# Splitting the scale, bound, power and low-half elementwise operations on GpSimd and the Vector engine into narrower column pieces

A Trainium2 kernel in raw Bass, reviewed for correctness before it was run.

## The reference

~~~python
import numpy as np
import jax
import jax.numpy as jnp
def _softmax(x, axis=-1):
    return jax.nn.softmax(x, axis=axis)
def _gelu(x):
    return jax.nn.gelu(x, approximate=True)
def _silu(x):
    return jax.nn.silu(x)
def _sigmoid(x):
    return jax.nn.sigmoid(x)
def _layernorm(x, axis=-1, eps=1e-05):
    m = jnp.mean(x, axis=axis, keepdims=True)
    v = jnp.var(x, axis=axis, keepdims=True)
    return (x - m) / jnp.sqrt(v + eps)
def _scatter_add(tgt, idx, src, axis=0):
    return tgt.at[idx].add(src)
def _segment_sum(src, seg, n):
    return jax.ops.segment_sum(src, seg, n)
kernel_name = 'mk_seq_postln_d1_jaxref_r8_14a54f'
def setup_inputs(seed: int=0):
    np.random.seed(seed)
    _w = jnp.asarray
    def _L0_attn_setup():
        import jax, jax.numpy as jnp
        import numpy as np
        HIDDEN = 512
        NUM_HEADS = 32
        NUM_KV_HEADS = 8
        HEAD_DIM = 128
        key = jax.random.key(seed)
        k0, k1, k2, k3, k4 = jax.random.split(key, 5)
        B, S = (1, 256)
        s = 0.02
        return {'hidden_states': jax.random.normal(k0, (B, S, HIDDEN), dtype=jnp.float32), 'Wq': jax.random.normal(k1, (HIDDEN, NUM_HEADS * HEAD_DIM), dtype=jnp.float32) * s, 'Wk': jax.random.normal(k2, (HIDDEN, NUM_KV_HEADS * HEAD_DIM), dtype=jnp.float32) * s, 'Wv': jax.random.normal(k3, (HIDDEN, NUM_KV_HEADS * HEAD_DIM), dtype=jnp.float32) * s, 'Wo': jax.random.normal(k4, (NUM_HEADS * HEAD_DIM, HIDDEN), dtype=jnp.float32) * s}
    _L0_attn_in = _L0_attn_setup()
    def _L0_ffn_setup():
        import jax, jax.numpy as jnp
        import numpy as np
        def sparsemax(z):
            E = z.shape[-1]
            z_sorted = -jnp.sort(-z, axis=-1)
            z_cum = jnp.cumsum(z_sorted, axis=-1)
            k = jnp.arange(1, E + 1, dtype=z.dtype)
            support = 1.0 + k * z_sorted > z_cum
            k_z = jnp.sum(support, axis=-1, keepdims=True)
            tau_sum = jnp.take_along_axis(z_cum, k_z.astype(jnp.int32) - 1, axis=-1)
            tau = (tau_sum - 1.0) / k_z.astype(z.dtype)
            return jnp.maximum(z - tau, 0.0)
        key = jax.random.key(seed)
        ks = jax.random.split(key, 6)
        B, S, D_IN, D_OUT, E, R = (8, 256, 512, 512, 8, 16)
        x = jax.random.normal(ks[0], (B, S, D_IN), dtype=jnp.float32)
        W_base = jax.random.normal(ks[1], (D_OUT, D_IN), dtype=jnp.float32) * D_IN ** (-0.5)
        b_base = jax.random.normal(ks[2], (D_OUT,), dtype=jnp.float32) * 0.01
        W_router = jax.random.normal(ks[3], (E, D_IN), dtype=jnp.float32) * D_IN ** (-0.5)
        b_router = jnp.zeros((E,), dtype=jnp.float32)
        lora_A = jax.random.normal(ks[4], (E, D_IN, R), dtype=jnp.float32) * D_IN ** (-0.5)
        lora_B = jnp.zeros((E, R, D_OUT), dtype=jnp.float32)
        return {'x': x, 'W_base': W_base, 'b_base': b_base, 'W_router': W_router, 'b_router': b_router, 'lora_A': lora_A, 'lora_B': lora_B}
    _L0_ffn_in = _L0_ffn_setup()
    _d = {'L0_attn_hidden_states': _L0_attn_in['hidden_states'], 'L0_attn_Wq': _L0_attn_in['Wq'], 'L0_attn_Wk': _L0_attn_in['Wk'], 'L0_attn_Wv': _L0_attn_in['Wv'], 'L0_attn_Wo': _L0_attn_in['Wo'], 'L0_ffn_W_base': _L0_ffn_in['W_base'], 'L0_ffn_b_base': _L0_ffn_in['b_base'], 'L0_ffn_W_router': _L0_ffn_in['W_router'], 'L0_ffn_b_router': _L0_ffn_in['b_router'], 'L0_ffn_lora_A': _L0_ffn_in['lora_A'], 'L0_ffn_lora_B': _L0_ffn_in['lora_B']}
    _x0 = _d['L0_attn_hidden_states']
    _d['L0_attn_hidden_states'] = jax.random.normal(jax.random.fold_in(jax.random.key(seed), 1), (2, 512, 512), dtype=_x0.dtype)
    del _x0
    return _d
def reference(L0_attn_hidden_states, L0_attn_Wq, L0_attn_Wk, L0_attn_Wv, L0_attn_Wo, L0_ffn_W_base, L0_ffn_b_base, L0_ffn_W_router, L0_ffn_b_router, L0_ffn_lora_A, L0_ffn_lora_B):
    def _L0_attn_ref(hidden_states, Wq, Wk, Wv, Wo):
        import jax, jax.numpy as jnp
        import numpy as np
        HIDDEN = 512
        NUM_HEADS = 32
        NUM_KV_HEADS = 8
        HEAD_DIM = 128
        B, S, _ = hidden_states.shape
        n_rep = NUM_HEADS // NUM_KV_HEADS
        q = (hidden_states @ Wq).reshape(B, S, NUM_HEADS, HEAD_DIM).transpose(0, 2, 1, 3)
        k = (hidden_states @ Wk).reshape(B, S, NUM_KV_HEADS, HEAD_DIM).transpose(0, 2, 1, 3)
        v = (hidden_states @ Wv).reshape(B, S, NUM_KV_HEADS, HEAD_DIM).transpose(0, 2, 1, 3)
        k = jnp.repeat(k, n_rep, axis=1)
        v = jnp.repeat(v, n_rep, axis=1)
        scale = HEAD_DIM ** (-0.5)
        scores = jnp.einsum('bhqd,bhkd->bhqk', q, k) * scale
        causal = jnp.tril(jnp.ones((S, S), dtype=bool))
        scores = jnp.where(causal[None, None], scores, jnp.float32(-jnp.inf))
        probs = jax.nn.softmax(scores, axis=-1)
        out = jnp.einsum('bhqk,bhkd->bhqd', probs, v)
        out = out.transpose(0, 2, 1, 3).reshape(B, S, NUM_HEADS * HEAD_DIM)
        return out @ Wo
    def _L0_ffn_ref(x, W_base, b_base, W_router, b_router, lora_A, lora_B):
        import jax, jax.numpy as jnp
        import numpy as np
        def sparsemax(z):
            E = z.shape[-1]
            z_sorted = -jnp.sort(-z, axis=-1)
            z_cum = jnp.cumsum(z_sorted, axis=-1)
            k = jnp.arange(1, E + 1, dtype=z.dtype)
            support = 1.0 + k * z_sorted > z_cum
            k_z = jnp.sum(support, axis=-1, keepdims=True)
            tau_sum = jnp.take_along_axis(z_cum, k_z.astype(jnp.int32) - 1, axis=-1)
            tau = (tau_sum - 1.0) / k_z.astype(z.dtype)
            return jnp.maximum(z - tau, 0.0)
        base_out = jnp.einsum('bsd,od->bso', x, W_base) + b_base
        logits = jnp.einsum('bsd,ed->bse', x, W_router) + b_router
        weights = sparsemax(logits)
        h = jnp.einsum('bsd,edr->bser', x, lora_A)
        expert_out = jnp.einsum('bser,bse,ero->bso', h, weights, lora_B)
        return base_out + expert_out
    x = L0_attn_hidden_states
    x = _layernorm(x + _L0_attn_ref(x, L0_attn_Wq, L0_attn_Wk, L0_attn_Wv, L0_attn_Wo), axis=-1)
    x = _layernorm(x + _L0_ffn_ref(x, L0_ffn_W_base, L0_ffn_b_base, L0_ffn_W_router, L0_ffn_b_router, L0_ffn_lora_A, L0_ffn_lora_B), axis=-1)
    return x
_drawn_inputs = setup_inputs
def setup_inputs(seed=0):
    import zlib
    import numpy as np
    out = dict(_drawn_inputs(seed))
    spreads = {'L0_ffn_b_router': (0.0, 0.525), 'L0_ffn_lora_B': (0.0, 0.1)}
    factors = {'L0_attn_Wq': 4.558, 'L0_attn_Wk': 4.49, 'L0_ffn_b_base': 8.0}
    for name, (base, spread) in spreads.items():
        noise = np.random.default_rng([zlib.crc32(name.encode()), seed]).standard_normal(out[name].shape)
        drawn = base * np.exp(spread * noise) if base else spread * noise
        out[name] = jnp.asarray(drawn.astype(out[name].dtype))
    for name, factor in factors.items():
        out[name] = (out[name] * factor).astype(out[name].dtype)
    return out
~~~

## The kernel before

This version passed the check below.

Parts that the change does not touch are left out, as marked.

~~~python
import numpy as np
import concourse.bass as bass
from concourse import mybir
from contextlib import ExitStack
G, B, NI, HG, C = 8, 2, 4, 4, 4
NU, NT = G * B, G * B * NI
SCALE = 128.0 ** -0.5
EPS = 1e-5
NV = 16
TWO15 = 32768.0
DOWN = 2.0 ** -24
BIG = 3.0e38
def v_slot(p, tt):
    return (8 * p + tt) % NV
def new_values(n):
    return [(n + 1) // 2] if n % 2 and (n + 1) // 2 < G // 2 else []
def reads(name, key):
    if name == "S":
        return [("K_lo", key[0] // NI)] + [("Q_lo", key[0] // NI, h) for h in range(HG)]
    if name == "PV":
        u = key[0] // NI
        return [("Vp_lo", u // B // 2, 4 * (u % B) + key[1])]
# ... lines 23 to 66 left out
FIRST_STEPS = (
# ... lines 68 to 94 left out
NEXT_STEPS = (
# ... lines 96 to 143 left out
LAST_STEPS = (
# ... lines 145 to 179 left out
FIRST = [("K", 0), ("Q", 0, 0), ("Q", 0, 1), ("Q", 0, 2), ("Q", 0, 3)]
# ... lines 181 to 188 left out
PIECES = ("wk", "x", "wq", "wv", "wo", "wra", "wb", "lb")
STAGES = {"A": [("x", 0), ("k", 0)], "B": [("q", 0)], "C": [("x", 1), ("v", 0)], "D": [("o", 0)]}
# ... lines 191 to 193 left out
FIRST_SCALES = {"A": [(0, "k")], "B": [(0, "q")], "C": [(1, "k"), (1, "q")]}
COLUMN = {x: c for c, x in enumerate(x for stage in STAGES.values() for x in stage)}
STAGE = {x: stage for stage, found in STAGES.items() for x in found}
NSC = len(COLUMN)
def columns(stage):
    return COLUMN[STAGES[stage][0]], COLUMN[STAGES[stage][-1]] + 1
ON_DVE = [("wq", 0, 0), ("wq", 0, 1), ("wv", 0, 0), ("wv", 0, 1), ("x", 0, 1), ("x", 0, 3), ("x", 1, 1), ("x", 1, 2)]
# ... lines 201 to 215 left out
def post_ln_block(nc, xT_d, x_d, wq_d, wk_d, wv_d, wo_d, wb_d, wra_d, lb_d, bb_d, br_d, out_d):
    f32, f32r, f16, bf16, i32 = mybir.dt.float32, mybir.dt.float32r, mybir.dt.float16, mybir.dt.bfloat16, mybir.dt.int32
    ALU, ACT = mybir.AluOpType, mybir.ActivationFunctionType
    ctx = ExitStack()
    with ctx:
        def sb(name, shape, dt=f32):
            return ctx.enter_context(nc.sbuf_tensor(name, shape, dt))
# ... lines 223 to 263 left out
        bank = [ctx.enter_context(nc.psum_tensor(f"bank{n}", [128, 512], f32)) for n in range(8)]
# ... lines 265 to 269 left out
        with ExitStack() as early:
            wq = early.enter_context(nc.sbuf_tensor("wq", [128, 2, 2, HG, 512], f16))
            wv = early.enter_context(nc.sbuf_tensor("wv", [128, 2, 1024], f16))
            wo = [early.enter_context(nc.sbuf_tensor("wo_even", [128, 2, HG, 512], f16))]
# ... lines 274 to 293 left out
        def count(kind, *key, by=1):
            if kind not in sems:
                sems[kind], number[kind], unit[kind] = ctx.enter_context(nc.semaphore(f"s_{kind}")), {}, by
# ... lines 297 to 381 left out
        for step in order:
# ... lines 383 to 410 left out
            elif name == "fin":
                give("A", ("base", key[0]), "ln2_dve" if key[0] == 7 else "ln2_act", key[0])
            elif name == "R":
                take("S", *step)
# ... lines 415 to 437 left out
        def halves(name, key):
# ... lines 439 to 446 left out
            if name == "wo":
                return [wo[key[0] % 2][:, s, key[1], :] for s in range(2)]
            return wra if name == "wra" else wb[key[0]] if name == "wb" else lb
        def scale_for(name, key):
            if name in ("wra", "wb", "lb"):
                return None
            of = (name[-1], key[0])
            c = COLUMN[of]
            return scale_of[:, c:c + 1], STAGE[of]
        def raw_of(name, key, blocks=False):
            at = raw_slot(name, *key)
            r = extra[:, at - 11, :] if at > 10 else raw[:, 512 * at:512 * at + (544 if name == "wra" else 512)]
            parts = {"wk": C, "wq": C, "wv": 2, "wra": C}.get(name)
            return r.rearrange("p (c n) -> p c n", c=parts) if parts and blocks else r
        def group(t, b):
            return 15 - (4 * (t % NI) + b), 32 * (4 * (t % NI) + b + 1)
# ... lines 463 to 466 left out
        def turned_of(t, j, s):
            w = 128 * (t % NI + 1)
            two = 2 * (t % 2)
            x = pT16[:, two:two + 2, 0:4 * w].rearrange("p a (s h n) -> p a s h n", s=2, h=2)
            c = t % NI - j
            return x[:, :, s, :, c * 128:(c + 1) * 128]
        def most_pieces(kind, n, m=None):
            if kind == "x":
                return [("x", n, c) for c in (range(C) if m is None else ((0, 1), (2,), (3,))[m])]
            if kind == "k":
                return [("wk", n)]
            return [("w" + kind, n, h) for h in range(2 if kind == "v" else HG)]
        def most_input(*of):
            at, to = (raw_slot(*most_pieces(*of)[m]) for m in (0, -1))
            return extra[:, at - 11:to - 10, :].rearrange("p a n -> p (a n)") if at > 10 else raw[:, 512 * at:512 * (to + 1)]
        def score_scale(t):
            u = t // NI
            return back_of[:, u // B, u % B:u % B + 1]
        def product_scale(*step):
            m = 2 * step[1] + "KQ".index(step[0])
            return first_scale[:, m:m + 1] if step in FIRST else DOWN
        def scales_back(g, x):
            return done("backs", ("ov" if x == 2 else "qk", g) if g else "BCD"[x])
        def groups(x):
            return x[:, :].rearrange("p (g n) -> p g n", n=32)
# ... lines 492 to 495 left out
        def _(eng):
            sp_ = Seen(eng)
            for name, *key in order:
                key = tuple(key)
                if name == "fetch":
                    if not on_act_queue(key):
                        for piece in before[key]:
                            sp_.wait_ge(*piece_done(*piece))
                            for step in first_readers(*piece):
                                sp_.wait_ge(*done(*step))
                        eng.dma_start(raw_of(key[0], key[1:], True), source(key[0], key[1:])).then_inc(sems[f"raw{pieces[key]}"], 16)
                elif name == "rows":
                    eng.dma_start(bb[:, :], bb_d.rearrange("(a n) -> a n", a=1).to_broadcast([128, 512])).then_inc(sems["bb"], 16)
                    eng.dma_start(br[:, :], br_d.rearrange("(a n) -> a n", a=1).to_broadcast([128, 8])).then_inc(sems["br"], 16)
                    eng.dma_start(y[:, :, :], x_d.rearrange("(k p) n -> p k n", p=128)).then_inc(sems["rows"], 16)
                elif name == "rest":
                    t, q = key
                    cols = 512 * (t % NI + 1)
                    sp_.wait_ge(*done("zeros", t, q))
                    sp_.wait_ge(*done("p_lo", t, q))
                    if t >= 2:
                        sp_.wait_ge(*done("PV", t - 2))
                    else:
                        for b in range(B):
                            for c in range(C):
# ... lines 521 to 523 left out
                    eng.dma_start_transpose(
                        pT16[:, 2 * (t % 2) + q, 0:cols].rearrange("p (c n) -> p c n", n=128),
                        p16[:, q, 0:cols]).then_inc(sems[f"turned{q}"], 16)
                elif name == "fin":
                    k, = key
                    sp_.wait_ge(*done("ln2_dve" if k == 7 else "ln2_act", k))
                    eng.dma_start(out_d[k * 128:(k + 1) * 128, :], y[:, k, :]).then_inc(sems["out"], 16)
            eng.wait_ge(sems["out"], 16 * 8)
        @block.gpsimd
        def _(eng):
            pool = Seen(eng)
            for name, *key in order:
                key = tuple(key)
                if name == "consts":
                    eng.memset(mask[:, :], 0.0).then_inc(sems["mask0"], 1)
                    eng.memset(ident[:, :], 0.0).then_inc(sems["ident0"], 1)
                    pool.wait_ge(*done("ident0"))
                    eng.affine_select(out=ident[:, :], in_=ident[:, :], compare_op=ALU.not_equal, fill=1.0,
                                      base=0, pattern=[[-1, 128]], channel_multiplier=1).then_inc(sems["ident"], 1)
                    eng.memset(ident16[:, :], 0.0).then_inc(sems["ident16_0"], 1)
                    pool.wait_ge(*done("ident16_0"))
                    eng.affine_select(out=ident16[:, :], in_=ident16[:, :], compare_op=ALU.not_equal, fill=1.0,
                                      base=0, pattern=[[-1, 128]], channel_multiplier=1).then_inc(sems["ident16"], 1)
                    eng.memset(mhalf[:, :], -0.5).then_inc(sems["mhalf"], 1)
                    eng.memset(ones8[:, :], 1.0).then_inc(sems["ones8"], 1)
                    for m in range(8):
                        made = eng.memset(ik[:, m:m + 1], 1.0 / (m + 1))
                    made.then_inc(sems["ik"], 1)
                    pool.wait_ge(*done("mask0"))
                    pool.wait_ge(*done("ident16"))
                    pool.wait_ge(*done("ik"))
                    for h in range(HG):
                        own = mask[32 * h:32 * (h + 1), 0:32]
                        made = eng.affine_select(out=own, in_=own, compare_op=ALU.is_ge, fill=-BIG, base=0, pattern=[[-1, 32]],
                                                 channel_multiplier=1)
                    made.then_inc(sems["mask"], 1)
                    pool.wait_ge(*done("mask"))
                elif name in PIECES and not on_dve(name, key):
                    hi, lo = halves(name, key)
                    scale = scale_for(name, key)
                    if name == "wb":
                        pool.wait_ge(*fetched("wb", *key))
                        diagonal = raw_of(name, key)[:, 128 * key[0]:128 * (key[0] + 1)]
                        eng.tensor_tensor(out=diagonal, in0=diagonal, in1=ident[:, :], op=ALU.add).then_inc(sems["with_one"], 1)
                    pool.wait_ge(*done("hi", name, *key))
                    if scale:
                        for step in first_readers(name, *key):
                            pool.wait_ge(*done(*step))
                        pool.wait_ge(*done("scales", scale[1]))
                        eng.tensor_scalar(raw_of(name, key), raw_of(name, key), scale[0], None,
                                          ALU.mult).then_inc(sems["scaled"], 1)
                        pool.wait_ge(*done("scaled", name, *key))
                    eng.tensor_tensor(out=lo, in0=raw_of(name, key), in1=hi if scale else hi.bitcast(f32),
                                      op=ALU.subtract).then_inc(sems["lo_pool"], 1)
                elif name == "norm":
                    t, q = key
                    w = 128 * (t % NI + 1)
                    if t:
                        pool.wait_ge(*done(f"turned{q}", t - 1))
                    both = p16[:, q, 0:4 * w].rearrange("p (s m n) -> p s m n", s=2, m=2)
                    for m in range(2 - q):
                        made = eng.memset(both[:, :, m, 0:96 - 32 * (2 * q + m)], 0.0)
                    made.then_inc(sems["zeros"], 1)
                elif name == "st1":
                    k, = key
                    n = k % 4
                    pool.wait_ge(*done("st1_mv", k))
                    eng.tensor_scalar(vs[:, n:n + 1], mv[:, n, 1:2], EPS, None, ALU.add).then_inc(sems["st1_var"], 1)
                    pool.wait_ge(*done("st1_var", k))
                    pool.wait_ge(*done("mhalf"))
                    eng.tensor_tensor(out=rstd[:, n:n + 1], in0=vs[:, n:n + 1], in1=mhalf[:, :],
                                      op=ALU.pow).then_inc(sems["st1"], 1)
                elif name == "st2" or name == "F" and key[0] < 5:
                    k, = key
                    n = k % 4
                    pool.wait_ge(*done("st2_mv", k))
                    eng.tensor_scalar(vs[:, 4 + n:5 + n], mv[:, 4 + n, 1:2], EPS, None, ALU.add).then_inc(sems["st2_var"], 1)
                    pool.wait_ge(*done("st2_var", k))
                    eng.tensor_tensor(out=rstd[:, 4 + n:5 + n], in0=vs[:, 4 + n:5 + n], in1=mhalf[:, :],
                                      op=ALU.pow).then_inc(sems["st2"], 1)
                    if k < 7:
                        pool.wait_ge(*done("st2", k))
                        eng.tensor_scalar(nmr[:, n:n + 1], mv[:, 4 + n, 0:1], -1.0, rstd[:, 4 + n:5 + n], ALU.mult,
                                          ALU.mult).then_inc(sems["nmr"], 1)
        @block.scalar
        def _(eng):
            act = Seen(eng)
            for name, *key in order:
                key = tuple(key)
                if name in PIECES:
                    hi, lo = halves(name, key)
                    scale = scale_for(name, key)
                    act.wait_ge(*fetched(name, *key))
                    if name == "wk" and key[0] >= 2:
# ... lines 618 to 626 left out
                    elif name == "wb":
                        act.wait_ge(*done("with_one", *key))
                        for h in range(HG):
                            act.wait_ge(*done("Q", NU - 1, h))
                    if scale:
                        act.wait_ge(*done("scales", scale[1]))
                        made = eng.activation(hi, raw_of(name, key), ACT.Copy, scale=scale[0])
                    else:
                        made = eng.activation(hi, raw_of(name, key), ACT.Copy)
                    made.then_inc(sems["hi"], 1)
                elif name == "table":
                    act.wait_ge(*done("mhalf"))
                    eng.activation(warm[:, :], mhalf[:, :], ACT.Exp).then_inc(sems["table"], 1)
                elif name == "fetch" and on_act_queue(key):
                    eng.dma_start(raw_of(key[0], key[1:], True), source(key[0], key[1:])).then_inc(sems[f"raw{pieces[key]}"], 16)
                elif name == "bias":
                    act.wait_ge(*done("bb"))
                    eng.activation(bb64[:, :], bb[:, :], ACT.Copy, scale=1 / 64).then_inc(sems["bb64_hi"], 1)
                elif name == "K_hi":
                    u, = key
# ... lines 647 to 649 left out
                    if ("K", *key) in FIRST:
                        act.wait_ge(*done("first_scale", u, "k"))
                    eng.activation(kT[:, u % 2, 0, :], psum("K", u)[:, :], ACT.Copy, scale=product_scale("K", u)).then_inc(sems["kT_hi"], 1)
                elif name == "Q_hi":
                    u, h = key
# ... lines 655 to 657 left out
                    if ("Q", *key) in FIRST:
                        act.wait_ge(*done("first_scale", u, "q"))
                    eng.activation(qT[:, u % 2, 0, :, h, :], groups(psum("Q", u, h)), ACT.Copy, scale=product_scale("Q", u, h)).then_inc(sems["qT_hi"], 1)
                elif name == "Vp_hi":
                    p, tt = key
                    act.wait_ge(*done("Vp", p, tt))
                    old = 8 * p + tt - NV
                    if old >= 0:
                        act.wait_ge(*done("PV", 4 * (2 * (2 * (old // 8) + 1) + old % 8 // 4) + 3))
                    eng.activation(v16[:, 0, v_slot(p, tt), :], psum("Vp", p, tt)[:, 0:256], ACT.Copy, scale=DOWN).then_inc(sems["v_hi"], 1)
                elif name == "exp":
                    t, h = key
                    w = group(t, h)[1]
                    k = 4 * (t % 2) + h
                    act.wait_ge(*done("max", t, h))
                    eng.activation(pr[:, t % 2, h, 0:w], pr[:, t % 2, h, 0:w], ACT.Exp, bias=mx[:, k:k + 1], scale=-1.0,
                                   accum_out=rs[:, k:k + 1]).then_inc(sems["exp"], 1)
                elif name == "norm":
                    t, q = key
                    act.wait_ge(*done("ri", t, q))
                    if t:
                        act.wait_ge(*done(f"turned{q}", t - 1))
                    for h in (2 * q, 2 * q + 1):
                        k = 4 * (t % 2) + h
                        eng.activation(halves_of_probs(t, h)[0], pr[:, t % 2, h, 0:group(t, h)[1]], ACT.Copy,
                                       scale=ri[:, 1, k:k + 1]).then_inc(sems["p_hi"], 1)
                elif name == "O_hi":
                    t, = key
                    act.wait_ge(*done("PV", t))
                    if t >= 2:
                        act.wait_ge(*done("W", t - 2))
                    eng.activation(oT[:, t % 2, 0, :], psum("PV", t)[:, :], ACT.Copy, scale=1 / TWO15).then_inc(sems["oT_hi"], 1)
                elif name == "zt":
                    k, = key
# ... lines 692 to 707 left out
                elif name == "fin" and key[0] < 7:
# ... lines 709 to 711 left out
                    eng.activation(y[:, k, :], psum("base", k)[:, :], ACT.Identity, bias=nmr[:, n:n + 1],
                                   scale=rstd[:, 4 + n:5 + n]).then_inc(sems["ln2_act"], 1)
        @block.vector
        def _(eng):
            dve = Seen(eng)
            for name, *key in order:
                key = tuple(key)
                if name in PIECES and on_dve(name, key):
                    hi, lo = halves(name, key)
                    scale = scale_for(name, key)
                    dve.wait_ge(*done("scales", scale[1]))
                    dve.wait_ge(*done("hi", name, *key))
                    eng.scalar_tensor_tensor(out=lo, in0=raw_of(name, key), scalar=scale[0], in1=hi, op0=ALU.mult,
                                             op1=ALU.subtract).then_inc(sems["lo_dve"], 1)
                elif name == "K_lo":
                    dve.wait_ge(*done("kT_hi", *key))
                    u, = key
                    eng.scalar_tensor_tensor(out=kT[:, u % 2, 1, :], in0=psum("K", u)[:, :], scalar=product_scale("K", u), in1=kT[:, u % 2, 0, :],
                                             op0=ALU.mult, op1=ALU.subtract).then_inc(sems["kT_lo"], 1)
                elif name == "Q_lo":
                    u, h = key
                    dve.wait_ge(*done("qT_hi", u, h))
                    eng.scalar_tensor_tensor(out=qT[:, u % 2, 1, :, h, :], in0=groups(psum("Q", u, h)), scalar=product_scale("Q", u, h),
                                             in1=qT[:, u % 2, 0, :, h, :], op0=ALU.mult, op1=ALU.subtract).then_inc(sems["qT_lo"], 1)
                elif name == "Vp_lo":
                    p, tt = key
                    s = v_slot(p, tt)
                    dve.wait_ge(*done("v_hi", p, tt))
                    eng.scalar_tensor_tensor(
                        out=v16[:, 1, s, :], in0=psum("Vp", p, tt)[:, 0:256], scalar=DOWN,
                        in1=v16[:, 0, s, :], op0=ALU.mult, op1=ALU.subtract).then_inc(sems["v_lo"], 1)
                elif name == "bias":
                    dve.wait_ge(*done("bb64_hi"))
                    low = bb64[64:128, :]
                    eng.scalar_tensor_tensor(out=low, in0=bb[64:128, :], scalar=1 / 64, in1=low.bitcast(f32), op0=ALU.mult,
                                             op1=ALU.subtract).then_inc(sems["bb64_lo"], 1)
                    dve.wait_ge(*done("ident"))
                    eng.tensor_scalar(ones_r[:, :], ident[:, :], 0.0, 1.0, ALU.mult, ALU.add).then_inc(sems["ones_r"], 1)
                elif name == "most":
                    for piece in most_pieces(*key):
                        dve.wait_ge(*done(f"raw{pieces[piece]}", *piece))
                    to = xmax[:, key[2]:key[2] + 1] if len(key) > 2 else rowmax[:, COLUMN[key]:COLUMN[key] + 1]
                    eng.tensor_reduce(out=to, in_=most_input(*key), axis=mybir.AxisListType.X, op=ALU.max,
                                      apply_absolute_value=True).then_inc(sems["most"], 1)
                elif name == "bits":
                    stage, = key
                    c0, c1 = columns(stage)
                    if stage == "A":
                        for m in range(3):
                            dve.wait_ge(*done("most", "x", 0, m))
                        eng.tensor_reduce(out=rowmax[:, c0:c0 + 1], in_=xmax[:, :], axis=mybir.AxisListType.X,
                                          op=ALU.max).then_inc(sems["most"], 1)
                    for of in STAGES[stage]:
                        dve.wait_ge(*done("most", *of))
                    eng.tensor_scalar(bound[:, c0:c1], rowmax[:, c0:c1], 2.0 ** -40, None, ALU.max).then_inc(sems["bound"], 1)
                    dve.wait_ge(*done("bound", stage))
                    eng.tensor_scalar(rowpower[:, c0:c1].bitcast(i32), bound[:, c0:c1].bitcast(i32), 0x7f800000, None,
                                      ALU.bitwise_and).then_inc(sems["rowpower"], 1)
                elif name == "factor":
                    stage, = key
                    c0, c1 = columns(stage)
                    dve.wait_ge(*done("turn", stage))
                    eng.tensor_reduce(out=power[:, c0:c1], in_=psum("turn", stage)[:, 0:128 * (c1 - c0)].rearrange("p (a n) -> p a n", n=128),
                                      axis=mybir.AxisListType.X, op=ALU.max).then_inc(sems["power"], 1)
                    dve.wait_ge(*done("power", stage))
                    eng.tensor_scalar(scale_of[:, c0:c1].bitcast(i32), power[:, c0:c1].bitcast(i32), -1.0, float(268 << 23),
                                      ALU.mult, ALU.add).then_inc(sems["scales"], 1)
                    p = {of: power[:, c:c + 1] for of, c in COLUMN.items()}
                    for kind, b in STAGES[stage]:
                        if kind == "x":
                            eng.tensor_scalar(xpower[:, b:b + 1], p[kind, b], 2.0 ** -18, None, ALU.mult)
                            eng.tensor_scalar(xpower2[:, b:b + 1], p[kind, b], p[kind, b], -SCALE * 2.0 ** -8, ALU.mult,
                                              ALU.mult).then_inc(sems["xpower"], 1)
                            dve.wait_ge(*done("xpower", b))
                    for u, of in FIRST_SCALES.get(stage, ()):
                        m = 2 * u + "kq".index(of)
                        dve.wait_ge(*done("scales", STAGE["x", u]))
                        dve.wait_ge(*done("scales", STAGE[of, 0]))
                        eng.tensor_scalar(first_scale[:, m:m + 1], scale_of[:, COLUMN["x", u]:COLUMN["x", u] + 1],
                                          scale_of[:, COLUMN[of, 0]:COLUMN[of, 0] + 1], DOWN, ALU.mult,
                                          ALU.mult).then_inc(sems["first_scale"], 1)
                    if stage in ("B", "C"):
                        b = "BC".index(stage)
                        out, x, one, two = back_of[:, 0, b:b + 1], xpower2[:, b:b + 1], ("q", 0), ("k", 0)
                    elif stage == "D":
                        out, x, one, two = back_of[:, 0, 2:4], xpower[:, :], ("v", 0), ("o", 0)
                    elif stage != "A":
                        n = stage[1]
                        out, x = (back_of[:, n, 0:2], xpower2[:, :]) if stage[0] == "qk" else (back_of[:, n, 2:4], xpower[:, :])
                        one, two = (("q", n), ("k", n)) if stage[0] == "qk" else (("v", n // 2), ("o", n))
                    if stage != "A":
                        for b in ("BC".index(stage),) if stage in ("B", "C") else range(B):
                            dve.wait_ge(*done("xpower", b))
                        dve.wait_ge(*done("power", STAGE[one]))
                        dve.wait_ge(*done("power", STAGE[two]))
                        eng.tensor_scalar(out, x, p[one], p[two], ALU.mult, ALU.mult).then_inc(sems["backs"], 1)
                elif name == "S":
                    t, h = key
                    w = group(t, h)[1]
                    k = 4 * (t % 2) + h
                    dve.wait_ge(*done("mask"))
                    if t > 1:
                        dve.wait_ge(*done("p_lo", t - 2, h // 2))
                    dve.wait_ge(*scales_back(t // NI // B, t // NI % B))
                    dve.wait_ge(*done("S", t, h))
                    eng.tensor_tensor_reduce(
                        out=pr[:, t % 2, h, 0:w], in0=psum("S", t, h)[:, 0:w], in1=mask[:, 0:w], scale=score_scale(t), scalar=BIG,
                        op0=ALU.add, op1=ALU.min, accum_out=mx[:, k:k + 1]).then_inc(sems["max"], 1)
                elif name == "inv":
                    t, q = key
                    k = 4 * (t % 2) + 2 * q
                    for h in (2 * q, 2 * q + 1):
                        dve.wait_ge(*done("exp", t, h))
                    eng.reciprocal(ri[:, 0, k:k + 2], rs[:, k:k + 2]).then_inc(sems["ri0"], 1)
                    dve.wait_ge(*done("ri0", t, q))
                    eng.tensor_scalar(ri[:, 1, k:k + 2], ri[:, 0, k:k + 2], TWO15, None, ALU.mult).then_inc(sems["ri"], 1)
                elif name == "rest":
                    t, q = key
                    dve.wait_ge(*done("ri", t, q))
                    for h in (2 * q, 2 * q + 1):
                        k = 4 * (t % 2) + h
                        hi, lo = halves_of_probs(t, h)
                        dve.wait_ge(*done("p_hi", t, h))
                        made = eng.scalar_tensor_tensor(out=lo, in0=pr[:, t % 2, h, 0:group(t, h)[1]], scalar=ri[:, 1, k:k + 1], in1=hi,
                                                        op0=ALU.mult, op1=ALU.subtract)
                    made.then_inc(sems["p_lo"], 1)
                elif name == "O_lo":
                    t, = key
                    dve.wait_ge(*done("oT_hi", t))
                    eng.scalar_tensor_tensor(
                        out=oT[:, t % 2, 1, :], in0=psum("PV", t)[:, :], scalar=1 / TWO15, in1=oT[:, t % 2, 0, :],
                        op0=ALU.mult, op1=ALU.subtract).then_inc(sems["oT_lo"], 1)
                elif name == "W" and key[1] == HG - 1:
                    t = key[0]
                    u, i = divmod(t, NI)
                    g, b = divmod(u, B)
                    k = 4 * b + i
                    dve.wait_ge(*(done("y", t - 8) if g else done("rows")))
                    dve.wait_ge(*scales_back(g, 2))
                    dve.wait_ge(*done("W", t))
                    eng.scalar_tensor_tensor(out=y[:, k, :], in0=psum("W", t)[:, :], scalar=back_of[:, g, 2 + b:3 + b], in1=y[:, k, :],
                                             op0=ALU.mult, op1=ALU.add).then_inc(sems["y"], 1)
                elif name == "st1":
                    k, = key
                    n = k % 4
                    dve.wait_ge(*done("y", 4 * (2 * (G - 1) + k // 4) + k % 4))
                    eng.bn_stats(st[:, n, :], y[:, k, :]).then_inc(sems["st1_bn"], 1)
                    dve.wait_ge(*done("st1_bn", k))
                    eng.bn_aggr(mv[:, n, :], st[:, n, :]).then_inc(sems["st1_mv"], 1)
                elif name == "ln1":
                    k, = key
                    n = k % 4
                    dve.wait_ge(*done("st1", k))
                    eng.tensor_scalar(y[:, k, :], y[:, k, :], mv[:, n, 0:1], rstd[:, n:n + 1], ALU.subtract,
                                      ALU.mult).then_inc(sems["ln1"], 1)
                elif name == "zt":
                    k, = key
                    dve.wait_ge(*done("zT_hi", k))
                    eng.tensor_tensor(out=zT[1][:, k % 2, :], in0=psum("zt", k)[:, :], in1=zT[0][:, k % 2, :].bitcast(f32),
                                      op=ALU.subtract).then_inc(sems["zT_lo"], 1)
                elif name == "sp":
                    k, = key
# ... lines 874 to 877 left out
                    eng.tensor_tensor(out=rl[:, q, :], in0=psum("R", k)[:, 0:136], in1=rl[:, q, :],
                                      op=ALU.add).then_inc(sems["ra"], 1)
                    dve.wait_ge(*done("br"))
                    dve.wait_ge(*done("ra", k))
                    eng.tensor_tensor(out=lg, in0=rl[:, q, 0:8], in1=br[:, :], op=ALU.add).then_inc(sems["sp0"], 1)
                    dve.wait_ge(*done("sp0", k))
                    eng.max(so, lg).then_inc(sems["sp1"], 1)
                    dve.wait_ge(*done("ones8"))
                    dve.wait_ge(*done("sp1", k))
                    eng.tensor_tensor_scan(cu, ones8[:, :], so, -1.0, ALU.mult, ALU.add).then_inc(sems["sp2"], 1)
                    dve.wait_ge(*done("ik"))
                    dve.wait_ge(*done("sp2", k))
                    eng.tensor_tensor_reduce(out=fk, in0=cu, in1=ik[:, :], scale=1.0, scalar=-BIG, op0=ALU.mult,
                                             op1=ALU.max, accum_out=tau).then_inc(sems["sp3"], 1)
                    dve.wait_ge(*done("sp3", k))
                    eng.tensor_scalar(w8, lg, tau, 0.0, ALU.subtract, ALU.max).then_inc(sems["sp4"], 1)
                    dve.wait_ge(*done("sp4", k))
                    eng.tensor_tensor(
                        out=hw[:, q, :].rearrange("p (a r) -> p a r", a=8),
                        in0=rl[:, q, 8:136].rearrange("p (a r) -> p a r", a=8),
                        in1=w8.rearrange("p (a r) -> p a r", r=1).to_broadcast([128, 8, 16]),
                        op=ALU.mult).then_inc(sems["hw"], 1)
                elif name == "ht":
                    q = key[0] % 2
                    dve.wait_ge(*done("hwT_hi", *key))
                    eng.tensor_tensor(out=hwT[1][:, q, :], in0=psum("ht", *key)[:, 0:128], in1=hwT[0][:, q, :].bitcast(f32),
                                      op=ALU.subtract).then_inc(sems["hwT_lo"], 1)
                elif name == "fin" and key[0] == 7:
                    dve.wait_ge(*done("st2", 7))
                    eng.tensor_scalar(y[:, 7, :], psum("base", 7)[:, :], mv[:, 7, 0:1], rstd[:, 7:8], ALU.subtract,
                                      ALU.mult).then_inc(sems["ln2_dve"], 1)
                if name == "st2" or name == "F" and key[0] < 5:
                    k, = key
# ... lines 911 to 916 left out
        def _(eng):
            pe = Seen(eng)
            half3 = ((0, 0), (0, 1), (1, 0))
            for name, *key in order:
                key = tuple(key)
                step = (name, key[0]) if name in ("PV", "W", "base") else (name, *key)
                if name in ("K", "Q", "Vp", "S", "zt", "R", "ht", "turn") or name in ("PV", "W", "base") and key[1] == 0:
                    if freed[step]:
# ... lines 925 to 929 left out
                elif name == "K":
# ... lines 931 to 934 left out
                    if ("K", u) in FIRST:
                        pe.wait_ge(*fetched("wk", 0))
                        for c in range(C):
                            pe.wait_ge(*fetched("x", b, c))
                            made = eng.matmul(out, raw_of("wk", (0,))[:, c * 128:(c + 1) * 128], raw_of("x", (b, c)), start=c == 0, stop=c == C - 1)
                        made.then_inc(sems["K"], 1)
                        continue
                    pe.wait_ge(*piece_done("wk", g))
                    for c in range(C):
                        pe.wait_ge(*done("hi", "x", b, c))
                        for w in range(2):
                            eng.matmul(out, wk[:, g % 2, w, c * 128:(c + 1) * 128], xs[c][0], start=c == 0 and w == 0, stop=False)
# ... lines 947 to 950 left out
                elif name == "Q":
# ... lines 952 to 954 left out
                    if ("Q", u, h) in FIRST:
                        pe.wait_ge(*fetched("wq", 0, h))
                        for c in range(C):
                            pe.wait_ge(*fetched("x", b, c))
                            made = eng.matmul(out, raw_of("wq", (0, h))[:, c * 128:(c + 1) * 128], raw_of("x", (b, c)), start=c == 0, stop=c == C - 1)
                        made.then_inc(sems["Q"], 1)
                        continue
# ... lines 962 to 992 left out
                elif name == "PV":
# ... lines 994 to 996 left out
                    s = v_slot(g // 2, 4 * b + j)
                    cols = slice((g % 2) * 128, (g % 2) * 128 + 128)
                    pe.wait_ge(*done("v_lo", g // 2, 4 * b + j))
                    for q in range(2):
# ... lines 1001 to 1017 left out
                elif name == "turn":
                    stage, = key
                    c0, c1 = columns(stage)
                    pe.wait_ge(*done("ident16"))
                    pe.wait_ge(*done("rowpower", stage))
                    for c in range(c0, c1):
                        upper = rowpower[:, c:c + 1].bitcast(bf16)[:, 1:2]
# ... lines 1025 to 1069 left out
def kernel(L0_attn_hidden_states, L0_attn_Wq, L0_attn_Wk, L0_attn_Wv, L0_attn_Wo, L0_ffn_W_base, L0_ffn_b_base,
# ... lines 1071 to 1085 left out
    args = [nc.dram_tensor(f"in_{n}", a.shape, mybir.dt.from_np(a.dtype), kind="ExternalInput").ap()
            for n, a in arrays.items()]
    args.append(nc.dram_tensor("out", (1024, 512), mybir.dt.float32, kind="ExternalOutput").ap())
# ... lines 1089 to 1092 left out
~~~

## The change

The change cuts several elementwise operations into narrower ones. On GpSimd, the in-place scaling of a raw piece and the subtraction that forms its low half run as two 256-column instructions. On the Vector engine, the small `tensor_scalar` operations for bounds, powers, scales, back factors and softmax reciprocals run one column at a time, so that each takes a short, simple path and neither engine keeps the other off their shared SBUF ports for long. Values and semaphore counts are meant to stay as they were, with the last instruction of each group carrying the group's increment.

~~~diff
--- before.py
+++ after.py
@@ -569,13 +569,17 @@
                     if scale:
                         for step in first_readers(name, *key):
                             pool.wait_ge(*done(*step))
                         pool.wait_ge(*done("scales", scale[1]))
-                        eng.tensor_scalar(raw_of(name, key), raw_of(name, key), scale[0], None,
-                                          ALU.mult).then_inc(sems["scaled"], 1)
+                        for cols in (slice(0, 256), slice(256, 512)):
+                            made = eng.tensor_scalar(raw_of(name, key)[:, cols], raw_of(name, key)[:, cols], scale[0], None, ALU.mult)
+                        made.then_inc(sems["scaled"], 1)
                         pool.wait_ge(*done("scaled", name, *key))
-                    eng.tensor_tensor(out=lo, in0=raw_of(name, key), in1=hi if scale else hi.bitcast(f32),
-                                      op=ALU.subtract).then_inc(sems["lo_pool"], 1)
+                        for cols in (slice(0, 256), slice(256, 512)):
+                            made = eng.tensor_tensor(out=lo[:, cols], in0=raw_of(name, key)[:, cols], in1=hi[:, cols], op=ALU.subtract)
+                        made.then_inc(sems["lo_pool"], 1)
+                    else:
+                        eng.tensor_tensor(out=lo, in0=raw_of(name, key), in1=hi.bitcast(f32), op=ALU.subtract).then_inc(sems["lo_pool"], 1)
                 elif name == "norm":
                     t, q = key
                     w = 128 * (t % NI + 1)
                     if t:
@@ -762,21 +766,27 @@
                         eng.tensor_reduce(out=rowmax[:, c0:c0 + 1], in_=xmax[:, :], axis=mybir.AxisListType.X,
                                           op=ALU.max).then_inc(sems["most"], 1)
                     for of in STAGES[stage]:
                         dve.wait_ge(*done("most", *of))
-                    eng.tensor_scalar(bound[:, c0:c1], rowmax[:, c0:c1], 2.0 ** -40, None, ALU.max).then_inc(sems["bound"], 1)
+                    for c in range(c0, c1):
+                        made = eng.tensor_scalar(bound[:, c:c + 1], rowmax[:, c:c + 1], 2.0 ** -40, None, ALU.max)
+                    made.then_inc(sems["bound"], 1)
                     dve.wait_ge(*done("bound", stage))
-                    eng.tensor_scalar(rowpower[:, c0:c1].bitcast(i32), bound[:, c0:c1].bitcast(i32), 0x7f800000, None,
-                                      ALU.bitwise_and).then_inc(sems["rowpower"], 1)
+                    for c in range(c0, c1):
+                        made = eng.tensor_scalar(rowpower[:, c:c + 1].bitcast(i32), bound[:, c:c + 1].bitcast(i32), 0x7f800000, None,
+                                                 ALU.bitwise_and)
+                    made.then_inc(sems["rowpower"], 1)
                 elif name == "factor":
                     stage, = key
                     c0, c1 = columns(stage)
                     dve.wait_ge(*done("turn", stage))
                     eng.tensor_reduce(out=power[:, c0:c1], in_=psum("turn", stage)[:, 0:128 * (c1 - c0)].rearrange("p (a n) -> p a n", n=128),
                                       axis=mybir.AxisListType.X, op=ALU.max).then_inc(sems["power"], 1)
                     dve.wait_ge(*done("power", stage))
-                    eng.tensor_scalar(scale_of[:, c0:c1].bitcast(i32), power[:, c0:c1].bitcast(i32), -1.0, float(268 << 23),
-                                      ALU.mult, ALU.add).then_inc(sems["scales"], 1)
+                    for c in range(c0, c1):
+                        made = eng.tensor_scalar(scale_of[:, c:c + 1].bitcast(i32), power[:, c:c + 1].bitcast(i32), -1.0, float(268 << 23),
+                                                 ALU.mult, ALU.add)
+                    made.then_inc(sems["scales"], 1)
                     p = {of: power[:, c:c + 1] for of, c in COLUMN.items()}
                     for kind, b in STAGES[stage]:
                         if kind == "x":
                             eng.tensor_scalar(xpower[:, b:b + 1], p[kind, b], 2.0 ** -18, None, ALU.mult)
@@ -803,9 +813,11 @@
                         for b in ("BC".index(stage),) if stage in ("B", "C") else range(B):
                             dve.wait_ge(*done("xpower", b))
                         dve.wait_ge(*done("power", STAGE[one]))
                         dve.wait_ge(*done("power", STAGE[two]))
-                        eng.tensor_scalar(out, x, p[one], p[two], ALU.mult, ALU.mult).then_inc(sems["backs"], 1)
+                        for c in range(1 if stage in ("B", "C") else B):
+                            made = eng.tensor_scalar(out[:, c:c + 1], x[:, c:c + 1], p[one], p[two], ALU.mult, ALU.mult)
+                        made.then_inc(sems["backs"], 1)
                 elif name == "S":
                     t, h = key
                     w = group(t, h)[1]
                     k = 4 * (t % 2) + h
@@ -823,9 +835,11 @@
                     for h in (2 * q, 2 * q + 1):
                         dve.wait_ge(*done("exp", t, h))
                     eng.reciprocal(ri[:, 0, k:k + 2], rs[:, k:k + 2]).then_inc(sems["ri0"], 1)
                     dve.wait_ge(*done("ri0", t, q))
-                    eng.tensor_scalar(ri[:, 1, k:k + 2], ri[:, 0, k:k + 2], TWO15, None, ALU.mult).then_inc(sems["ri"], 1)
+                    for c in (k, k + 1):
+                        made = eng.tensor_scalar(ri[:, 1, c:c + 1], ri[:, 0, c:c + 1], TWO15, None, ALU.mult)
+                    made.then_inc(sems["ri"], 1)
                 elif name == "rest":
                     t, q = key
                     dve.wait_ge(*done("ri", t, q))
                     for h in (2 * q, 2 * q + 1):
~~~

## The check

The check is the build for the chip, then a run in the instruction-level simulator with its race detector on. The run must end, and the outputs must be finite and agree with the reference within bounds. The ways it can end:

A. it passes
B. a data race: two accesses to the same memory (SBUF, PSUM or DRAM) that nothing orders, a PSUM bank conflict among them
C. a semaphore race: a wait that different increments can meet, or an increment or clear that is not ordered with a wait and can change what the wait sees
D. deadlock or hang: instructions wait on each other for ever, whether the build finds the cycle, the simulator stops, or the run times out
E. NaN or inf turns up in an output or on the way
F. wrong values: finite, but they differ from the reference by more than the check allows
G. a read of memory that was never written or still holds another tile's data, or an access out of bounds
H. the build refuses the kernel: no space, an operand or instruction that the hardware rules do not allow, or a check of the builder such as low-precision accumulation
I. the chip stops the program with an error

## The review, before the run

The main risk is that the first instruction of each group no longer carries an increment. Everything that relied on the group's semaphore now relies on in-order completion within one engine.

**GpSimd `scaled`.** Two `tensor_scalar` instructions cover columns 0–255 and 256–511 of `raw_of(name, key)`, and `made.then_inc(sems["scaled"], 1)` sits on the second.
- The subtractions run after `pool.wait_ge(*done("scaled", name, *key))`. The first half is older on the same queue, and each core finishes its share of an instruction before starting the next, so the wait covers both halves.
- The old code already relies on this on GpSimd and passed. Eight `ik` memsets, four `mask` selects and two `zeros` memsets per `("norm", t, 0)` each signal only on the last, and other engines or a DMA read the results.
- The overwrite of the raw data still follows the waits on `hi`, on `first_readers` and on `scales`. All of these stand before the first half.

**GpSimd `lo_pool`.** There is still one increment per piece. PE's reads of `lo` and the refetch of the raw slot both wait for the second half, which is younger than the first. The `else` branch keeps the old full-width instruction with `hi.bitcast(f32)` for `wra`, `wb` and `lb`. The 544-column `wra` therefore never meets the 512-column split.

**Shapes.** Every scaled piece (`x`, `wk`, `wq`, `wv`, `wo`) has a raw view of `[128, 512]`, either from `raw` or from `extra[:, at - 11, :]`. The visible `wo` view is `[128, 512]`, and the allocations of `wq` and `wv` allow the same. The other lines of `halves` are hidden. However, the old `tensor_tensor` paired `lo`, the raw view and `hi` directly, and PE slices `wk` and uses `xs[c][0]` as flat 512-column operands. The slices 0:256 and 256:512 cover each once.

**Vector `bound`, `rowpower`, `scales`.** `range(c0, c1)` has at least one column, so `made` is always set.
- Stage A has columns 0 and 1, B has 2, C has 3 and 4, and D has 5. Each gets one write and each group one increment.
- `rowpower` reads `bound` after its wait. PE's `turn` reads all columns after `rowpower`.
- The Vector engine already signals once for two instructions in `p_lo`, whose output a DMA reads, so this pattern is proven there too.
- The one-column `bitcast(i32)` keeps the element size. The products and sums are multiples of 2^23, exact in fp32 as before.

**`backs`.** In B and C, `out` and `x` are one column and the loop runs once with `c = 0`. In D and the later stages, `out` is two columns of `back_of`, `x` is `xpower[:, :]` or `xpower2[:, :]`, and the loop runs `B = 2` times. The scalars `p[one]` and `p[two]` are the same per-partition columns. Waits on `xpower` and `power` precede both writes.

**`ri`.** For `k = 4 * (t % 2) + 2 * q`, the loop covers `k` and `k + 1`, exactly the old slice. The `ri0` wait precedes both writes. ACT's `norm` and the Vector `rest` wait on `ri`, which the second write raises. Reuse of the columns at `t + 2` is ordered as before: for ACT's reads through the `p_hi` waits in `rest`, for the Vector engine's own reads through the `p_lo` waits in `S`.

**Names.** The new loop variable `c` does not disturb `p = {of: power[:, c:c + 1] for of, c in COLUMN.items()}`, since a comprehension has its own scope. `k` is not overwritten in `inv`, and `cols` in the GpSimd block is not read elsewhere there.

**Counts and deadlock.** No increment is added or removed, and no wait moves across an instruction it could block. Values held by `done(...)` stay true, and no new wait cycle can arise.

**Numerics and other memory.** Each element gets the same operation, operands and dtype. No PSUM access changes, and no column is left unwritten.

The place that deserves the least trust is the GpSimd split. It depends on the hidden lines of `halves` returning flat 512-column views and on completion order covering the unsignalled half. The shape evidence and the existing `ik`, `mask` and `zeros` groups support both.

A 94%, B 2%, C 0.5%, D 0.5%, E 0.5%, F 1%, G 0.5%, H 1%, I 0%.

Forecast: A.

## The result

The version passed the check. It also gave the right result on a Trainium2 chip.

## Which parts matter

Each of these was run through the same check:

- the change without its part at lines 573 to 577 (from `eng.tensor_scalar(raw_of(name, key), raw_of(name, key), scale[0], None`) of the kernel before: passed the check
- the change without its part at lines 766 to 769 (from `eng.tensor_scalar(bound[:, c0:c1], rowmax[:, c0:c1], 2.0 ** -40, None,`) of the kernel before: passed the check
- the change without its part at lines 777 to 778 (from `eng.tensor_scalar(scale_of[:, c0:c1].bitcast(i32), power[:, c0:c1].bit`) of the kernel before: passed the check

## Why

The change keeps every operand, operation and dtype. It only splits each instruction by column, and the increment stays on the last piece. So three things have to hold: the pieces cover the old columns exactly, the last increment stands for all pieces, and each group still counts one.

**GpSimd scaling.** The two `tensor_scalar` pieces write columns 0–255 and 256–511 of the same raw view, in place, and neither touches the other's columns. The second carries `made.then_inc(sems["scaled"], 1)`. The subtractions come after `pool.wait_ge(*done("scaled", name, *key))`.

The Trainium skill's GPSIMD Engine Reference says a core starts the next instruction when it has finished its share of the last, and that completion needs all eight cores. When the second piece completes, every core has therefore finished its share of the first. All pieces cover the same partitions, so no core needs another's rows.

An increment on each half would have broken the count. With one increment still counted per raw piece, `done("scaled", ...)` could be met before the second half was done, so the wait would no longer stand for both halves (not run).

**GpSimd subtraction.** `lo_pool` also rises once per piece, on the second half. The `else` keeps the full-width form for `wb`, `lb` and `wra`. That matters because `raw_of` gives `wra` 544 columns, and a split at 256 and 512 would have left 32 of them without a low half (not run). The `hi.bitcast(f32)` also stays in that branch, while the scaled pieces use `hi` as it is.

**Vector columns.** `STAGES` as printed gives stage A columns 0 and 1, B column 2, C columns 3 and 4, and D column 5. Each of these four stages therefore runs one or two pieces; the later stages are not in the printed lines. Every stage gives one increment for `bound`, `rowpower` and `scales`. The next read waits for that increment, for example `dve.wait_ge(*done("bound", stage))` and PE's `pe.wait_ge(*done("rowpower", stage))`.

The earlier kernel already used this form on the same engine. `xpower` is written without an increment, the following `xpower2` write carries `sems["xpower"]`, and `backs` reads either one after `done("xpower", b)`. That version passed.

**Scale arithmetic.** `float(268 << 23)` and the powers are multiples of 2^23 with few significant bits, so the fp32 result is exact. The floor of `2.0 ** -40` keeps the exponent field at 87 or more, so the result is at most 181 << 23 and fits an int32. Splitting by column changes none of this.

**`backs` and `ri`.** In stages B and C, `out` and `x` are one column wide and the loop runs once. In D and the later stages both are two wide and it runs `B` = 2 times. A fixed `range(B)` would have asked for `out[:, 1:2]` of a one-column view in B and C (not run). For `ri`, the loop `for c in (k, k + 1)` covers exactly the old `k:k + 2`, after `done("ri0", t, q)`.

**What the runs settle.** The full change passed. So did the change without the GpSimd part, without the `bound` and `rowpower` part, and without the `scales` part. None of these three is needed for the rest of the change to pass. The `backs` and `ri` splits were present in every one of these runs and were not removed separately. The bodies of `halves` and `done` are partly or wholly left out, so their shapes and counts are inferred from use and from the passes.

## On a chip

The version also gave the right result on a Trainium2 chip, so the chip has confirmed the values once. The Trainium skill's page VectorE: DVE Perf Modes reports stale reads between consecutive Vector instructions with no semaphore. In the code as printed, the reads shown after these pieces come after a wait on the last piece; nothing shown says whether the split changed the speed.

## The review in hindsight

The forecast of A was right. The deciding step was the opening one: the first piece of each group has lost its increment, so "Everything that relied on the group's semaphore now relies on in-order completion within one engine." The review then closed this separately for GpSimd and Vector with groups in the passing kernel that also signal only on their last instruction: `ik`, `mask`, `zeros` and `p_lo`.

It also found two places where the split could have gone wrong by shape. The 544-column `wra` stays in the `else` branch, and `backs` is one column wide in stages B and C. The count of one increment per group was checked against the stages' columns.

A closer precedent was available on the Vector engine: the unsignalled `xpower` write before the signalled `xpower2`, read later by `backs`. It has the same engine and the same instruction as the new loops and, like `bound`, a reader on the Vector engine. Naming the hidden lines of `halves` as the least certain place was fair, and the run without the GpSimd part and the full run both passed.

## What to carry to other kernels

When one compute instruction is cut into pieces on one engine, check that the pieces cover the old columns for every tensor that reaches that branch, that only the last piece increments, and that each reader waits for that increment. Look for a group of the same form on the same engine in the version that passed. This does not carry over to a DMA cut into pieces, because DMA completions do not come in issue order. On GpSimd, check also that an instruction which reads partitions that a different core wrote waits on the writer's semaphore: the Trainium skill's GPSIMD Engine Reference says consecutive instructions are not a barrier between cores.
